# A change to a kernel

A Trainium2 kernel in Tile for eight cores. Each change is traced through the code before it is run; then its result is given, and at the end why.

## The inputs

From the reference program:

~~~python
kernel_name = 'mk_adaln_d2_jaxref_r8_20d611'
~~~

The reference program's inputs, by name, type and shape, before any split over the cores:

~~~text
L0_attn_x: bfloat16 [8, 256, 256]
L0_attn_Wq: bfloat16 [256, 256]
L0_attn_Wk: bfloat16 [256, 64]
L0_attn_Wv: bfloat16 [256, 64]
L0_attn_Wo: bfloat16 [256, 256]
L0_ffn_W1: bfloat16 [1024, 256]
L0_ffn_W2: bfloat16 [256, 1024]
L0_ffn_W3: bfloat16 [1024, 256]
L0_c: bfloat16 [8, 256]
L0_wmod: bfloat16 [256, 1536]
L1_attn_Wq: bfloat16 [256, 2048]
L1_attn_bq: bfloat16 [2048]
L1_attn_Wk: bfloat16 [256, 128]
L1_attn_bk: bfloat16 [128]
L1_attn_Wv: bfloat16 [256, 128]
L1_attn_bv: bfloat16 [128]
L1_attn_Wo: bfloat16 [2048, 256]
L1_attn_bo: bfloat16 [256]
L1_ffn_gate_w: bfloat16 [16, 256]
L1_ffn_w13: bfloat16 [16, 352, 256]
L1_ffn_w2: bfloat16 [16, 256, 176]
L1_ffn_sw13: bfloat16 [704, 256]
L1_ffn_sw2: bfloat16 [256, 352]
L1_c: bfloat16 [8, 256]
L1_wmod: bfloat16 [256, 1536]
~~~

## The kernel

This version passes the check below. Parts that the changes do not touch are left out, as marked.

~~~python
import contextlib
import numpy as np
import ml_dtypes
from concourse import mybir
import concourse.bass as bass
BF = mybir.dt.bfloat16
F32 = mybir.dt.float32
ALU = mybir.AluOpType
ACTF = mybir.ActivationFunctionType
AX = mybir.AxisListType
SOLO = False
FALLBACK = True
# ... lines 13 to 18 stand in the diff
    return {"L0_attn_x": (b, None, None), "L0_c": (b, None), "L1_c": (b, None)}
def _consts():
    p = np.arange(128)
    t = np.arange(256)
    theta = (1.0 / 10000.0 ** (np.arange(0, 8, 2, dtype=np.float32) / 8)).astype(np.float32)
    ang = t[None, :].astype(np.float32) * theta[p % 4][:, None]
    cs = np.concatenate([np.cos(ang), np.sin(ang)], axis=1).astype(np.float32)
    ident = np.eye(128)
    had = np.array([[(-1.0) ** bin(i & j).count("1") for j in range(128)] for i in range(128)])
    tri = np.where(t[None, :128] >= p[:, None], 0.0, -30000.0)
    hsel = (p[:, None] // 8 == np.arange(16)[None, :]).astype(np.float32)
    cb = np.concatenate([ident, had, tri, hsel, np.zeros((128, 112))], axis=1).astype(ml_dtypes.bfloat16)
    rep = np.zeros((64, 2, 4, 128), np.float32)
    for m in range(2):
        for j in range(4):
            for gg in range(4):
# ... lines 35 to 37 left out
def kernel(tc, ins, outs):
    nc = tc.nc
    V, S, G, T = nc.vector, nc.scalar, nc.gpsimd, nc.tensor
# ... lines 41 to 45 left out
    with contextlib.ExitStack() as es:
        es.enter_context(nc.allow_non_contiguous_dma(reason="small transposed vectors"))
        sb = es.enter_context(tc.sbuf_pool(name="sb", bufs=1))
        wk = es.enter_context(tc.sbuf_pool(name="wk", bufs=3))
        at = es.enter_context(tc.sbuf_pool(name="at", bufs=10))
        pp = es.enter_context(tc.psum_pool(name="pp", bufs=6))
        dr = es.enter_context(tc.tile_pool(name="dr", bufs=1, space=bass.MemoryType.DRAM))
        shared = {}
        def bank(dt=F32, name="bk"):
            if dt in shared:
                return shared[dt]
            return pp.tile([128, 512 if dt == F32 else 1024], dt, tag="b", name=name)
        def cbank(name):
            return pp.tile([128, 512], F32, tag="c", bufs=2, name=name)
# ... lines 60 to 64 left out
        wm = [sb.tile([128, 2, 1536], BF, name=f"wm{l}") for l in range(2)]
        wmd = [ins[f"L{l}_wmod"].rearrange("(k p) n -> p k n", p=128) for l in range(2)]
# ... lines 67 to 72 left out
        D = nc.sync.dma_start
        DT = nc.sync.dma_start_transpose
        D(out=x[:], in_=ins["L0_attn_x"][0].rearrange("(i p) d -> p i d", p=128))
        D(out=cT[:, 0, :], in_=ins["L0_c"].rearrange("o (k p) -> p (o k)", p=128))
        D(out=wkk[:], in_=ins["L0_attn_Wk"].rearrange("(k p) n -> p k n", p=128))
        D(out=wm[0][:, :, 0:512], in_=wmd[0][:, :, 0:512])
        D(out=wq[:], in_=ins["L0_attn_Wq"].rearrange("(k p) n -> p k n", p=128))
        D(out=cb[:], in_=cb_d[:, :])
        D(out=cs[:], in_=cs_d[:, :].rearrange("p (a t) -> p a t", a=2))
        D(out=rep[:], in_=rep_d[:, :].rearrange("p (a n) -> p a n", a=8))
        D(out=wv[:], in_=ins["L0_attn_Wv"].rearrange("(k p) n -> p k n", p=128))
        D(out=wm[0][:, :, 512:1536], in_=wmd[0][:, :, 512:1536])
        w2t = sb.tile([128, 8, 256], BF, name="w2t")
        DT(out=w2t[:], in_=ins["L0_ffn_W2"][:, :])
        ident, had, tri, hsel = cb[:, 0:128], cb[:, 128:256], cb[:, 256:384], cb[:, 384:400]
        wo0 = sb.tile([128, 2, 256], BF, name="wo0")
        D(out=wo0[:], in_=ins["L0_attn_Wo"].rearrange("(k p) n -> p k n", p=128))
# ... lines 90 to 100 stand in the diff
        D(out=wv1[:], in_=ins["L1_attn_Wv"].rearrange("(k p) n -> p k n", p=128))
        bcol = sb.tile([128, 2], BF, name="bcol")
        D(out=bcol[:, 0:1], in_=ins["L1_attn_bk"].rearrange("(p o) -> p o", o=1))
        D(out=bcol[:, 1:2], in_=ins["L1_attn_bv"].rearrange("(p o) -> p o", o=1))
        brow = sb.tile([1, 256], BF, name="brow")
        D(out=brow[:], in_=ins["L1_attn_bo"].rearrange("(o n) -> o n", o=1))
        w2n = sb.tile([128, 16, 2, 176], BF, name="w2n")
        D(out=w2n[:], in_=ins["L1_ffn_w2"].rearrange("e (p k) i -> p e (k i)", k=2).rearrange("p e (k i) -> p e k i", k=2))
# ... lines 109 to 111 left out
        for f in range(2):
            for s_ in range(2):
                D(out=w13d[f, s_], in_=w13s[f, s_])
        sw2n = sb.tile([128, 2, 384], BF, name="sw2n")
        D(out=sw2n[:, :, 0:352], in_=ins["L1_ffn_sw2"].rearrange("(p k) i -> p k i", k=2))
# ... lines 117 to 129 left out
        zt = sb.tile([128, 512], BF, name="zt")
        V.memset(zt[:], 0.0)
# ... lines 132 to 134 left out
        G.memset(vaug[:], 1.0)
        cw = sb.tile([128, 2, 128], BF, name="cw")
        G.memset(cw[:], 0.0)
        sx = sb.tile([128, 2, 18], F32, name="sx")
        G.memset(sx[:], 2.0)
        esel = sb.tile([128, 2, 128], BF, name="esel")
        G.memset(esel[:], 1.0)
        for f in range(2):
            ev = esel[:, f, :].rearrange("p (e i) -> p e i", i=16)
            G.affine_select(out=ev, in_=ev, pattern=[[1, 8], [0, 16]], compare_op=ALU.is_equal, fill=0.0, base=8 * f, channel_multiplier=-1)
# ... lines 145 to 151 stand in the diff
            S.activation(se[l][:], cT[:, l, :], ACTF.Exp, scale=-1.0)
        def silu_hi(l):
            V.tensor_scalar(se[l][:], se[l][:], 1.0, None, op0=ALU.add)
            V.reciprocal(se[l][:], se[l][:])
            V.tensor_tensor(scp[:, l, :, 0], cT[:, l, :], se[l][:], op=ALU.mult)
        def silu_lo(l):
            V.tensor_tensor(scf[l][:], cT[:, l, :], se[l][:], op=ALU.mult)
            V.tensor_tensor(scp[:, l, :, 1], scf[l][:], scp[:, l, :, 0], op=ALU.subtract)
        def mod_mm(l, halves, gates):
            ps = bank(name="mc")
            for half in halves:
                for a in range(2):
                    seg = (0, 1, 3, 4)[half * 2 + a]
                    for m in range(2):
                        c = half * 4 + a * 2 + m
                        for k in range(2):
                            T.matmul(ps[:, c:c + 1], wm[l][:, k, seg * 256 + m * 128:seg * 256 + m * 128 + 128], scp[:, l, k, 0:1], start=(k == 0), stop=(k == 1))
            if gates:
                for a in range(2):
                    for m in range(2):
                        for k in range(2):
                            o = (2, 5)[a] * 256 + m * 128
                            c = 8 + (a * 2 + m) * 2
                            T.matmul(ps[:, c:c + 2], wm[l][:, k, o:o + 128], scp[:, l, k, :], start=(k == 0), stop=(k == 1))
            return ps
        def mod_ev(l, halves, ps):
            for half in halves:
                V.tensor_copy(mcol[l][:, 2 * half, :], ps[:, 4 * half:4 * half + 2])
                V.tensor_scalar(mcol[l][:, 2 * half + 1, :], ps[:, 4 * half + 2:4 * half + 4], 1.0, None, op0=ALU.add)
        def gate_ev(l, ps):
            gl = sb.tile([128, 4], F32, name=f"gl{l}")
            g = sb.tile([128, 4], F32, name=f"g{l}")
            pv = ps[:, 8:16].rearrange("p (c h) -> p c h", h=2)
            ga = sb.tile([128, 4], F32, name=f"ga{l}")
            gg = sb.tile([128, 4], F32, name=f"gg{l}")
            gh = sb.tile([128, 2, 4], BF, name=f"gh{l}")
            V.tensor_copy(gl[:], pv[:, :, 1])
            V.tensor_tensor(g[:], pv[:, :, 0], gl[:], op=ALU.add)
            V.scalar_tensor_tensor(out=ga[:], in0=g[:], scalar=-1.0, in1=g[:], op0=ALU.mult, op1=ALU.max)
            V.tensor_scalar(gg[:], g[:], 0.0, 2.0, op0=ALU.is_ge, op1=ALU.mult)
            V.tensor_scalar(ga[:], ga[:], 0.25, None, op0=ALU.max)
# ... lines 193 to 198 stand in the diff
            for c in range(4):
                for h in range(2):
                    T.matmul(ps[:, c * 128:(c + 1) * 128], gh[:, h, c:c + 1].to_broadcast([128, 128]), ident, start=(h == 0), stop=(h == 1))
            return ps
        class LN:
            def __init__(self, xt, l, half, name):
                self.xt, self.l, self.half = xt, l, half
                self.hT = sb.tile([128, 2, 256], BF, name=name)
# ... lines 207 to 210 left out
            def stat(self, *ii):
                sts = []
                for i in ii:
                    st = wk.tile([128, 6], F32, name="st")
                    V.bn_stats(st[:], self.xt[:, i, :])
                    sts.append(st)
                for i, st in zip(ii, sts):
                    V.bn_aggr(self.mv[i][:], st[:])
            def rstd(self, *ii):
                for i in ii:
                    S.activation(self.rs[i][:], self.mv[i][:, 1:2], ACTF.Ln, bias=epsc[:, 0:1])
                for i in ii:
                    S.activation(self.rs[i][:], self.rs[i][:], ACTF.Exp, scale=-0.5)
            def norm(self, i):
                V.tensor_scalar(self.xn[:, i, :], self.xt[:, i, :], self.mv[i][:, 0:1], self.rs[i][:, 0:1], op0=ALU.subtract, op1=ALU.mult)
            def trans(self, i, alloc=True):
                if alloc:
                    self.tp[i] = [bank(BF, name="lnt"), bank(BF, name="lnt")]
                for k in range(2):
                    T.transpose(self.tp[i][k][:, k * 128:(k + 1) * 128], self.xn[:, i, k * 128:(k + 1) * 128], ident)
# ... lines 231 to 238 left out
        ctxp = [cbank(name=f"ctx{i}") for i in range(2)]
        def zero(b):
            T.matmul(b[:], zt[:, 0:128], zt[:], start=True, stop=True, skip_group_check=True)
        def fill(n, w=224):
            for _ in range(n):
                T.matmul(ctxp[1][:, 288:288 + w], zt[:, 0:128], zt[:, 0:w], start=False, stop=True, skip_group_check=True)
# ... lines 245 to 268 left out
        mps = mod_mm(0, (0,), False)
# ... lines 270 to 277 left out
        hT = ln.hT
# ... lines 279 to 286 left out
        qr = sb.tile([128, 2, 256], BF, name="qr")
        qu = sb.tile([128, 2, 2, 256], BF, name="qu")
        kx = sb.tile([128, 2, 4, 256], BF, name="kx")
        def q_mm(m):
            ps = bank(name="qps")
            for a, w in enumerate((wq, wqr)):
                for k in range(2):
                    T.matmul(ps[:, a * 256:(a + 1) * 256], w[:, k, m * 128:(m + 1) * 128], hT[:, k, :], start=(k == 0), stop=(k == 1))
            return ps
        def q_rope(m, ps):
            V.tensor_tensor(qu[:, m], ps[:].rearrange("p (a t) -> p a t", a=2), cs[:], op=ALU.mult)
            V.tensor_tensor(qr[:, m, :], qu[:, m, 0, :], qu[:, m, 1, :], op=ALU.add)
        def kx_mm(m, jp):
            ps = bank(name="kxp")
            for jj in range(2):
                T.matmul(ps[:, jj * 256:(jj + 1) * 256], rep[:, m * 4 + jp * 2 + jj, :], kr[:], start=True, stop=True)
            return ps
        def kx_ev(m, jp, ps, act):
# ... lines 305 to 311 stand in the diff
                T.matmul(vps[:, i * 64:(i + 1) * 64], hT[:, k, i * 128:(i + 1) * 128], wv[:, k, :], start=(k == 0), stop=(k == 1))
# ... lines 313 to 318 stand in the diff
        def scores(b):
# ... lines 320 to 334 stand in the diff
            P = at.tile([128, 512], BF, name="P")
            S.activation(P[:], sbank[b][gg][:], ACTF.Exp, scale=isq)
            Pt[b, gg] = P
        def av(b):
            m, sub = batches[b]
            for gg in range(4):
                g, P = m * 4 + gg, Pt[b, gg]
                for jj in range(2 if sub < 2 else 4):
                    h = g * 4 + (2 * sub + jj if sub < 2 else jj)
                    o = slice(h * 9, h * 9 + 9)
                    if sub < 2:
                        T.matmul(ctxp[0][:, o], P[:, jj * 256:jj * 256 + 128], vaug[:, 0, g, :], start=False, stop=True, skip_group_check=True)
                        T.matmul(ctxp[1][:, o], P[:, jj * 256 + 128:jj * 256 + 256], vaug[:, 0, g, :], start=False, stop=True, skip_group_check=True)
                    else:
                        T.matmul(ctxp[1][:, o], P[:, jj * 128:jj * 128 + 128], vaug[:, 1, g, :], start=False, stop=True, skip_group_check=True)
        def wo_sum(h0, h1):
            for h in range(h0, h1):
# ... lines 352 to 361 stand in the diff
        G.tensor_scalar(hadn[:], had, -1.0, None, op0=ALU.mult)
        G.tensor_tensor(ksq[:], kr[:], kr[:], op=ALU.mult)
# ... lines 364 to 390 stand in the diff
            for f in range(2):
# ... lines 392 to 435 stand in the diff
        cn = sb.tile([128, 2, 256], BF, name="cn")
        ctxT = sb.tile([128, 2, 256], BF, name="ctxT")
        x1 = sb.tile([128, 2, 256], F32, name="x1")
        rdt = [sb.tile([128, 32], F32, name=f"rdt{i}") for i in range(2)]
        ln1 = LN(x1, 0, 1, "h1")
        def ctx_norm(i):
            cv = ctxp[i][:, 0:288].rearrange("p (h d) -> p h d", d=9)
            V.reciprocal(rdt[i][:], cv[:, :, 8])
            V.tensor_tensor(cn[:, i].rearrange("p (h d) -> p h d", d=8), cv[:, :, 0:8], rdt[i][:].unsqueeze(2).to_broadcast([128, 32, 8]), op=ALU.mult)
        def ctx_tr(i, act):
            tp = bank(BF, name="ctp")
            for k in range(2):
                T.transpose(tp[:, k * 128:(k + 1) * 128], cn[:, i, k * 128:(k + 1) * 128], ident)
            (S.copy if act else V.tensor_copy)(ctxT[:, :, i * 128:(i + 1) * 128], tp[:, 0:256].rearrange("p (k t) -> p k t", k=2))
        def ctx_wo(i):
            op = bank(name="op")
# ... lines 452 to 476 stand in the diff
            T.matmul(ps[:], had, cur[:, 2 * q:2 * q + 2, :], start=True, stop=False)
            T.matmul(ps[:], hadn[:] if sgn else had, cur[:, 4 + 2 * q:6 + 2 * q, :], start=False, stop=True)
            return ps
# ... lines 480 to 494 stand in the diff
            shared[F32], shared[BF] = bank(name="fb"), bank(BF, name="fbb")
            kf = sb.tile([128, 2, 256], BF, name="kf")
            for m in range(2):
                V.tensor_tensor(kf[:, m, :], kx[:, m, 0, :], kx[:, m, 1, :], op=ALU.add)
                V.tensor_tensor(kf[:, m, :], kf[:, m, :], kx[:, m, 2, :], op=ALU.add)
                V.tensor_tensor(kf[:, m, :], kf[:, m, :], kx[:, m, 3, :], op=ALU.add)
            vrep = sb.tile([128, 2, 256], BF, name="vrep")
            for i in range(2):
                V.tensor_copy(vrep[:, i, :].rearrange("p (g j d) -> p g j d", g=8, j=4), vaug[:, i, :, 0:8].unsqueeze(2).to_broadcast([128, 8, 4, 8]))
            hself = sb.tile([128, 16], F32, name="hself")
            V.tensor_copy(hself[:], hsel)
            with tc.For_i(0, 16, 1) as hh:
                for m in range(2):
                    qz = wk.tile([128, 256], BF, name="qz")
                    V.tensor_scalar(qz[:], qr[:, m, :], hself[:, bass.ds(hh, 1)], None, op0=ALU.mult)
                    for i in range(2):
# ... lines 511 to 514 left out
                        ss = wk.tile([128, 256], F32, name="ss")
                        V.tensor_copy(ss[:, 0:n], sp[:, 0:n])
                        G.affine_select(out=ss[:, 0:n], in_=ss[:, 0:n], pattern=[[-1, n]], compare_op=ALU.is_ge, fill=-3.0e38, base=128 * i, channel_multiplier=1)
                        mx = wk.tile([128, 4], F32, name="mx")
                        V.tensor_reduce(mx[:, 0:1], ss[:, 0:n], axis=AX.X, op=ALU.max)
                        V.tensor_scalar(mx[:, 1:2], mx[:, 0:1], -isq, None, op0=ALU.mult)
                        pe = wk.tile([128, 256], BF, name="pe")
                        S.activation(pe[:, 0:n], ss[:, 0:n], ACTF.Exp, scale=isq, bias=mx[:, 1:2], accum_out=mx[:, 2:3])
                        V.reciprocal(mx[:, 3:4], mx[:, 2:3])
                        tp = bank(BF, name="tp")
                        pt = wk.tile([128, 256], BF, name="pt")
                        cp = bank(name="cp")[:, 256:264]
                        for k in range(i + 1):
                            T.transpose(tp[:, k * 128:(k + 1) * 128], pe[:, k * 128:(k + 1) * 128], ident)
                        V.tensor_copy(pt[:, 0:n], tp[:, 0:n])
                        for k in range(i + 1):
                            T.matmul(cp, pt[:, k * 128:(k + 1) * 128], vrep[:, k, cols], start=(k == 0), stop=(k == i))
# ... lines 532 to 541 stand in the diff
            with tc.If(ok == 0):
                exact_attention()
        hT = ln1.hT
        a0 = sb.tile([128, 8, 256], BF, name="a0")
        def ffn_up(i, q):
            gp, up = bank(name="gp"), bank(name="up")
            for ps, w in ((gp, w1t), (up, w3t)):
                for mm in range(4):
                    m = 4 * q + mm
                    for k in range(2):
                        T.matmul(ps[:, mm * 128:(mm + 1) * 128], w[:, k, m * 128:(m + 1) * 128], hT[:, k, i * 128:(i + 1) * 128], start=(k == 0), stop=(k == 1))
            return gp, up
        def ffn_act(i, q, gu):
# ... lines 555 to 584 stand in the diff
        ln2 = LN(x2, 1, 0, "h2")
        def ffn_down(i):
            yp = cbank(name="yp")
            for k in range(8):
                T.matmul(yp[:, 0:256], a0[:, k, i * 128:(i + 1) * 128], w2h[:, k, :], start=(k == 0), stop=(k == 7))
            V.tensor_tensor(x2[:, i, :], yp[:, 0:256], x1[:, i, :], op=ALU.add)
            ln2.stat(i)
# ... lines 592 to 601 stand in the diff
        for i in range(2):
            ln2.evac(i, 0, True)
            ln2.evac(i, 1, False)
        hT = ln2.hT
        kT = sb.tile([128, 256], BF, name="kT")
        vT = sb.tile([128, 256], BF, name="vT")
        kvp = [bank(name="kvp") for _ in range(2)]
        for a, w in enumerate((wv1, wk1)):
            for k in range(2):
# ... lines 611 to 616 stand in the diff
        vwp = bank(name="vwp")
        for k in range(2):
# ... lines 619 to 624 stand in the diff
        rd1 = sb.tile([128, 2], F32, name="rd1")
        P1 = sb.tile([128, 2, 256], BF, name="P1")
        PT = sb.tile([128, 2, 2, 128], BF, name="PT")
        x3 = sb.tile([128, 2, 256], F32, name="x3")
        ln3 = LN(x3, 1, 1, "h3")
        for i in range(2):
            V.tensor_reduce(nm[:, i:i + 1], sp1[i][:, 0:256], axis=AX.X, op=ALU.max, negate=True)
            S.activation(P1[:, i, :], sp1[i][:, 0:256], ACTF.Exp, bias=nm[:, i:i + 1], accum_out=den1[:, i:i + 1])
        S.copy(vw[:].rearrange("p i d -> p (i d)"), vwp[:])
        for i in range(2):
            tp = bank(BF, name="p1t")
            for k in range(2):
# ... lines 637 to 642 stand in the diff
                T.matmul(ap[:, 0:256], PT[:, i, k, :], vw[:, k, :], start=(k == 0), stop=(k == 1))
# ... lines 644 to 652 stand in the diff
        A = sb.tile([128, 26, 256], BF, name="A", tag="big0")
        G.memset(A[96:128, 2, :], 0.0)
        hT = ln3.hT
        lg = bank(name="lg")
        for i in range(2):
            for k in range(2):
                T.matmul(lg[:, i * 16:(i + 1) * 16], hT[:, k, i * 128:(i + 1) * 128], gwt[:, k, :], start=(k == 0), stop=(k == 1))
# ... lines 660 to 662 left out
        V.tensor_reduce(gm[:], lgv, axis=AX.X, op=ALU.max, negate=True)
        for i in range(2):
            S.activation(sx[:, i, 0:16], lgv[:, i, :], ACTF.Exp, bias=gm[:, i:i + 1], accum_out=gsum[:, i:i + 1])
        S.preload_act_table_set("silu_and_others")
# ... lines 667 to 671 left out
        units = [([wsh(0), wsh(1)], None), ([wsh(2)], None)]
        for f in range(2):
            for j in range(0, 10, 2):
                units.append(([wex(f, j), wex(f, j + 1)], f))
# ... lines 676 to 682 stand in the diff
                        T.matmul(ps[0:t[1], a * 256:(a + 1) * 256], t[w][:, k], hT[:, k, :], start=(k == 0), stop=(k == 1))
            return gb_, ub_
        def unit_act(u, gu):
            tl, f = units[u]
            n, w = tl[0][1], 256 * len(tl)
            sg = wk.tile([128, 512], BF, name="sg2")
            S.activation(sg[0:n, 0:w], gu[0][0:n, 0:w], ACTF.Silu)
            d = tl[1][0] - tl[0][0] if len(tl) > 1 else 1
            dst = A[0:n, tl[0][0]:tl[0][0] + d + 1:d, :] if len(tl) > 1 else A[0:n, tl[0][0]:tl[0][0] + 1, :]
# ... lines 692 to 705 stand in the diff
                T.matmul(yps[i][:, 0:256], A[:, idx, i * 128:(i + 1) * 128], w, start=(cnt[i] == 0), stop=(cnt[i] == 24))
                cnt[i] += 1
        NU = len(units)
        gus = [unit_mm(0), unit_mm(1)]
# ... lines 710 to 716 left out
        V.tensor_tensor(rp[:, :, 0:16], sx[:, :, 0:16], rp[:, :, 0:16], op=ALU.subtract)
        V.tensor_reduce(ws[:], rp[:, :, 0:16], axis=AX.X, op=ALU.add)
        V.scalar_tensor_tensor(out=ws[:], in0=gsum[:], scalar=1e-20, in1=ws[:], op0=ALU.mult, op1=ALU.add)
        V.reciprocal(ws[:], ws[:])
        V.tensor_tensor(cw[:, :, 0:16], rp[:, :, 0:16], ws[:].unsqueeze(2).to_broadcast([128, 2, 16]), op=ALU.mult)
        ctp2 = bank(BF, name="ctp2")
        for i in range(2):
            T.transpose(ctp2[:, i * 128:(i + 1) * 128], cw[:, i, :], ident)
        cTT = sb.tile([128, 256], BF, name="cTT")
        V.tensor_copy(cTT[:], ctp2[:, 0:256])
        unit_act(0, gus[0])
        gus.append(unit_mm(2))
        Cp = bank(name="Cp")
        for f in range(2):
# ... lines 731 to 742 stand in the diff
            y_mm(1, u)
        for u in range(NU - 2, NU):
            y_mm(0, u)
        for u in range(2, NU):
            y_mm(1, u)
        obs = [sb.tile([128, 256], BF, name=f"ob{i}") for i in range(2)]
        for i in range(2):
            yt = wk.tile([128, 256], F32, name="yt")
            V.tensor_tensor(yt[:].rearrange("q (p k) -> q k p", k=2), yps[i][:, 0:256].rearrange("q (k p) -> q k p", k=2), gbr[1].rearrange("q (p k) -> q k p", k=2), op=ALU.mult)
# ... lines 752 to 763 stand in the diff
                with tc.collective(replica_groups=[list(range(8))], shared_outs=[every[:]], sems=1) as cc:
                    (recv,) = cc.sems
                    cc.remote_dma_broadcast_einops(every[:], obs[i][:], remote_sem=recv, repeat="R p f -> S p R f")
                    cc.wait_inc(recv, 16, acquire=[every[:]])
                nc.sync.dma_start(out=outs[0].rearrange("r (i p) d -> i p r d", p=128)[i], in_=every[:])
~~~

## The check

Each version is built for the chip and then run in the instruction-level simulator with its race detector on. The run must end, and the outputs must be finite and agree with the reference within bounds. A version can fail by a data race, a semaphore race, a deadlock, NaN or inf, wrong values, a read of memory that it has not written, or a refusal by the build. The simulator fills memory that was never written with NaN and refuses most reads of bytes that still belong to an earlier tile. Tile gives a tile its slot at its first write; tiles of one tag take their slots in the order in which the code first writes them, while other ready work may be reordered; a deadlock over slots is found when the kernel is built.

## Change 1, to the kernel above

~~~diff
--- before.py
+++ after.py
@@ -13,6 +13,7 @@
 SAFE_BOUND = 2.0 * np.sqrt(8.0) * 60.0
 EPS = 1e-5
 WARM = 12
+POOL_UNITS = (3, 6, 8)
 OK_ENGINES = mybir.ALL_ENGINES
 def input_shard_spec():
     b = ("core_a", "core_b", "hbm")
@@ -90,11 +91,11 @@
         D(out=cT[:, 1, :], in_=ins["L1_c"].rearrange("o (k p) -> p (o k)", p=128))
         wo1 = sb.tile([128, 16, 256], BF, name="wo1", tag="big2")
         D(out=wo1[:], in_=ins["L1_attn_Wo"].rearrange("(h p) n -> p h n", p=128))
+        D(out=wm[1][:], in_=wmd[1])
         w1t = sb.tile([128, 2, 1024], BF, name="w1t")
         DT(out=w1t[:], in_=ins["L0_ffn_W1"][:, :])
         w3t = sb.tile([128, 2, 1024], BF, name="w3t")
         DT(out=w3t[:], in_=ins["L0_ffn_W3"][:, :])
-        D(out=wm[1][:], in_=wmd[1])
         wk1 = sb.tile([128, 2, 128], BF, name="wk1")
         wv1 = sb.tile([128, 2, 128], BF, name="wv1")
         D(out=wk1[:], in_=ins["L1_attn_Wk"].rearrange("(k p) n -> p k n", p=128))
@@ -145,7 +146,7 @@
         G.memset(sw2n[:, :, 352:384], 0.0)
         scp = sb.tile([128, 2, 2, 2], BF, name="scp")
         mcol = [sb.tile([128, 4, 2], F32, name=f"mcol{l}") for l in range(2)]
-        gbr = [sb.tile([128, 256], F32, name="gbr0"), None]
+        gbr = [None, None]
         scf = [sb.tile([128, 2], F32, name=f"scf{l}") for l in range(2)]
         se = [sb.tile([128, 2], F32, name=f"se{l}") for l in range(2)]
         def silu_exp(l):
@@ -193,6 +194,22 @@
             V.scalar_tensor_tensor(out=gg[:], in0=gg[:], scalar=1.0, in1=ga[:], op0=ALU.subtract, op1=ALU.mult)
             V.tensor_copy(gh[:, 0, :], gg[:])
             V.tensor_tensor(gh[:, 1, :], gg[:], gh[:, 0, :], op=ALU.subtract)
+            return gh
+        def gate_ev_pool(l, ps):
+            t = [sb.tile([128, 4], F32, name=f"gp{l}{n}") for n in range(4)]
+            gh = sb.tile([128, 2, 4], BF, name=f"gh{l}")
+            pv = ps[:, 8:16].rearrange("p (c h) -> p c h", h=2)
+            G.tensor_tensor(t[0][:], pv[:, :, 0], pv[:, :, 1], op=ALU.add)
+            G.tensor_scalar(t[1][:], t[0][:], 0.0, 2.0, op0=ALU.is_ge, op1=ALU.mult)
+            G.tensor_scalar(t[1][:], t[1][:], -1.0, None, op0=ALU.add)
+            G.tensor_tensor(t[2][:], t[0][:], t[1][:], op=ALU.mult)
+            G.tensor_scalar(t[2][:], t[2][:], 0.25, None, op0=ALU.max)
+            G.tensor_tensor(t[3][:], t[2][:], t[1][:], op=ALU.mult)
+            G.tensor_copy(gh[:, 0, :], t[3][:])
+            G.tensor_tensor(gh[:, 1, :], t[3][:], gh[:, 0, :], op=ALU.subtract)
+            for half in range(2):
+                G.tensor_copy(mcol[l][:, 2 * half, :], ps[:, 4 * half:4 * half + 2])
+                G.tensor_scalar(mcol[l][:, 2 * half + 1, :], ps[:, 4 * half + 2:4 * half + 4], 1.0, None, op0=ALU.add)
             return gh
         def gate_bc(gh):
             ps = bank(name="gbc")
@@ -305,7 +322,6 @@
             o = kx[:, m, 2 * jp:2 * jp + 2, :].rearrange("p j t -> p (j t)")
             (S.copy if act else V.tensor_copy)(o, ps[:])
         qp = q_mm(0)
-        silu_lo(0)
         vps = bank(name="vps")
         for i in range(2):
             for k in range(2):
@@ -313,6 +329,11 @@
         kp = kx_mm(0, 0)
         kx_ev(0, 0, kp, True)
         q_rope(0, qp)
+        kp = kx_mm(0, 1)
+        kx_ev(0, 1, kp, False)
+        qp = q_mm(1)
+        q_rope(1, qp)
+        silu_lo(0)
         S.copy(vaug[:, :, :, 0:8], vps[:, 0:128].rearrange("p (i g d) -> p i g d", i=2, g=8))
         batches = [(0, 0), (0, 1), (1, 0), (1, 1), (0, 2), (1, 2)]
         sbank, Pt = {}, {}
@@ -320,15 +341,17 @@
             m, sub = batches[b]
             sps = [bank(name="sp") for _ in range(4)]
             nj = 2 if sub < 2 else 4
-            for gg in range(4):
-                T.matmul(sps[gg][:].rearrange("p (j t) -> p j t", j=nj)[:, :, 0:128], ident, tri.unsqueeze(1).to_broadcast([128, nj, 128]), start=True, stop=False, skip_group_check=True)
-            for jj in range(2 if sub < 2 else 4):
-                for gg in range(4):
-                    r = slice(32 * gg, 32 * gg + 32)
-                    if sub < 2:
-                        T.matmul(sps[gg][:, jj * 256:(jj + 1) * 256], kx[r, m, 2 * sub + jj, 0:128], qr[r, m, :], start=False, stop=True, skip_group_check=True)
-                    else:
-                        T.matmul(sps[gg][:, jj * 128:(jj + 1) * 128], kx[r, m, jj, 128:256], qr[r, m, 128:256], start=False, stop=True, skip_group_check=True)
+            for half in range(2):
+                gs = (2 * half, 2 * half + 1)
+                for gg in gs:
+                    T.matmul(sps[gg][:].rearrange("p (j t) -> p j t", j=nj)[:, :, 0:128], ident, tri.unsqueeze(1).to_broadcast([128, nj, 128]), start=True, stop=False, skip_group_check=True)
+                for jj in range(nj):
+                    for gg in gs:
+                        r = slice(32 * gg, 32 * gg + 32)
+                        if sub < 2:
+                            T.matmul(sps[gg][:, jj * 256:(jj + 1) * 256], kx[r, m, 2 * sub + jj, 0:128], qr[r, m, :], start=False, stop=True, skip_group_check=True)
+                        else:
+                            T.matmul(sps[gg][:, jj * 128:(jj + 1) * 128], kx[r, m, jj, 128:256], qr[r, m, 128:256], start=False, stop=True, skip_group_check=True)
             sbank[b] = sps
         def soft(b, gg):
             m, sub = batches[b]
@@ -352,10 +375,9 @@
                 for i in range(2):
                     T.matmul(ctxp[i][:, 384:512], ident, wo1[:, h, i * 128:(i + 1) * 128], start=False, stop=True, skip_group_check=True)
         scores(0)
-        kp = kx_mm(0, 1)
-        kx_ev(0, 1, kp, False)
-        qp = q_mm(1)
-        q_rope(1, qp)
+        for m in range(2):
+            kp = kx_mm(1, m)
+            kx_ev(1, m, kp, False)
         qsq = sb.tile([128, 2, 256], BF, name="qsq")
         ksq = sb.tile([64, 256], BF, name="ksq")
         hadn = sb.tile([128, 128], BF, name="hadn")
@@ -364,27 +386,63 @@
         G.tensor_tensor(qsq[:], qr[:], qr[:], op=ALU.mult)
         for gg in range(4):
             soft(0, gg)
-        kp = kx_mm(1, 0)
-        kx_ev(1, 0, kp, False)
         scores(1)
+        fill(4)
         mps = mod_mm(0, (1,), True)
+        mod_ev(0, (1,), mps)
+        gh = gate_ev(0, mps)
         av(0)
-        kp = kx_mm(1, 1)
-        kx_ev(1, 1, kp, False)
         for gg in range(4):
             soft(1, gg)
-        mod_ev(0, (1,), mps)
-        gh = gate_ev(0, mps)
         scores(2)
+        wo_sum(0, 4)
+        av(1)
         gbc = gate_bc(gh)
-        wo_sum(0, 6)
-        av(1)
         wo0g = sb.tile([128, 2, 256], BF, name="wo0g")
-        V.tensor_copy(gbr[0][:], gbc[:, 256:512])
+        gbb = sb.tile([128, 256], BF, name="gbb")
+        V.tensor_copy(gbb[:], gbc[:, 256:512])
         V.tensor_tensor(wo0g[:], wo0[:], gbc[:, 0:256].unsqueeze(1).to_broadcast([128, 2, 256]), op=ALU.mult)
+        silu_exp(1)
+        for gg in range(4):
+            soft(2, gg)
+        silu_hi(1)
+        silu_lo(1)
         w2g = sb.tile([128, 8, 256], BF, name="w2g", tag="big1")
-        V.tensor_tensor(w2g[:], w2t[:], gbr[0][:].unsqueeze(1).to_broadcast([128, 8, 256]), op=ALU.mult)
+        V.tensor_tensor(w2g[:], w2t[:], gbb[:].unsqueeze(1).to_broadcast([128, 8, 256]), op=ALU.mult)
         cur = w2g
+        nmx = sb.tile([128, 2], F32, name="nmx")
+        nmb = sb.tile([128, 2], BF, name="nmb")
+        scores(3)
+        nps = bank(name="nps")
+        for m in range(2):
+            for i in range(2):
+                c = (m * 2 + i) * 16
+                T.matmul(nps[:, c:c + 16], qsq[:, m, i * 128:(i + 1) * 128], hsel, start=True, stop=True)
+        for i in range(2):
+            T.matmul(nps[:, 64 + i * 8:72 + i * 8], ksq[:, i * 128:(i + 1) * 128], hsel[0:64, 0:8], start=True, stop=True)
+        wo_sum(4, 7)
+        av(2)
+        fill(1)
+        V.tensor_reduce(nmx[:, 0:1], nps[:, 0:64], axis=AX.X, op=ALU.max)
+        V.tensor_reduce(nmx[:, 1:2], nps[:, 64:80], axis=AX.X, op=ALU.max)
+        V.tensor_copy(nmb[:], nmx[:])
+        def fwht(s, E):
+            nxt = sb.tile([128, 8, 256], BF, name=f"fw{s}", tag=("big0", "fw1")[s])
+            d = 1 << s
+            cv = cur[:].rearrange("p (a two b) n -> p a two b n", two=2, b=d)
+            nv = nxt[:].rearrange("p (a two b) n -> p a two b n", two=2, b=d)
+            E.tensor_tensor(nv[:, :, 0], cv[:, :, 0], cv[:, :, 1], op=ALU.add)
+            E.tensor_tensor(nv[:, :, 1], cv[:, :, 0], cv[:, :, 1], op=ALU.subtract)
+            return nxt
+        cur = fwht(0, V)
+        cur = fwht(1, V)
+        for gg in range(4):
+            soft(3, gg)
+        scores(4)
+        mps = mod_mm(1, (0, 1), True)
+        mraw = sb.tile([128, 16], F32, name="mraw")
+        V.tensor_copy(mraw[:], mps[:, 0:16])
+        gh = gate_ev_pool(1, mraw)
         for k in range(2):
             src = w2n[:, :, k, :].rearrange("p (f e) (j i) -> p f j e i", f=2, i=16)
             dst = w2p[:, k].rearrange("p (f j) (e i) -> p f j e i", f=2, i=16)
@@ -392,44 +450,7 @@
                 G.tensor_copy(dst[:, f], src[:, f])
             DT(out=w2tt[:, k], in_=w2p[:, k].rearrange("p t c -> p (t c)"))
             DT(out=sw2t[:, k], in_=sw2n[:, k])
-        silu_exp(1)
-        for gg in range(4):
-            soft(2, gg)
-        silu_hi(1)
-        silu_lo(1)
-        nps = bank(name="nps")
-        for m in range(2):
-            for i in range(2):
-                c = (m * 2 + i) * 16
-                T.matmul(nps[:, c:c + 16], qsq[:, m, i * 128:(i + 1) * 128], hsel, start=True, stop=True)
-        for i in range(2):
-            T.matmul(nps[:, 64 + i * 8:72 + i * 8], ksq[:, i * 128:(i + 1) * 128], hsel[0:64, 0:8], start=True, stop=True)
-        nmx = sb.tile([128, 2], F32, name="nmx")
-        nmb = sb.tile([128, 2], BF, name="nmb")
-        V.tensor_reduce(nmx[:, 0:1], nps[:, 0:64], axis=AX.X, op=ALU.max)
-        V.tensor_reduce(nmx[:, 1:2], nps[:, 64:80], axis=AX.X, op=ALU.max)
-        V.tensor_copy(nmb[:], nmx[:])
-        scores(3)
-        wo_sum(6, 12)
-        av(2)
-        for s in range(2):
-            nxt = sb.tile([128, 8, 256], F32 if s < 1 else BF, name=f"fw{s}", tag=("big0", "fw1")[s])
-            d = 1 << s
-            cv = cur[:].rearrange("p (a two b) n -> p a two b n", two=2, b=d)
-            nv = nxt[:].rearrange("p (a two b) n -> p a two b n", two=2, b=d)
-            V.tensor_tensor(nv[:, :, 0], cv[:, :, 0], cv[:, :, 1], op=ALU.add)
-            V.tensor_tensor(nv[:, :, 1], cv[:, :, 0], cv[:, :, 1], op=ALU.subtract)
-            cur = nxt
-        for gg in range(4):
-            soft(3, gg)
-        nrow = bank(name="nrow")
-        for c in range(2):
-            T.matmul(nrow[0:1, c * 128:(c + 1) * 128], nmb[:, c:c + 1], ident, start=True, stop=True)
-        nr2 = sb.tile([1, 2], F32, name="nr2")
-        V.tensor_reduce(nr2[:], nrow[0:1, 0:256].rearrange("p (c t) -> p c t", c=2), axis=AX.X, op=ALU.max)
-        scores(4)
-        wo_sum(12, 16)
-        mps = mod_mm(1, (0, 1), True)
+        wo_sum(7, 9)
         av(3)
         okf = sb.tile([1, 1], F32, name="okf")
         oki = sb.tile([1, 1], mybir.dt.int32, name="oki")
@@ -452,25 +473,25 @@
             for k in range(2):
                 T.matmul(op[:, 0:256], ctxT[:, k, i * 128:(i + 1) * 128], wo0g[:, k, :], start=(k == 0), stop=(k == 1))
             V.tensor_tensor(x1[:, i, :], op[:, 0:256], x[:, i, :], op=ALU.add)
-        V.tensor_tensor(okf[:], nr2[:, 0:1], nr2[:, 1:2], op=ALU.add)
-        V.tensor_scalar(oki[:], okf[:], SAFE_BOUND, None, op0=ALU.is_le)
         ctx_norm(0)
+        nr2 = sb.tile([1, 2], F32, name="nr2")
         for gg in range(4):
             soft(4, gg)
-        mod_ev(1, (0, 1), mps)
-        gh = gate_ev(1, mps)
         scores(5)
+        nrow = bank(name="nrow")
+        for c in range(2):
+            T.matmul(nrow[0:1, c * 128:(c + 1) * 128], nmb[:, c:c + 1], ident, start=True, stop=True)
+        wo_sum(9, 16)
         ctx_tr(0, False)
-        gbc = gate_bc(gh)
         gar = sb.tile([128, 512], F32, name="gar")
         gbr[1] = gar[:, 256:512]
         wo1g = sb.tile([128, 256], BF, name="wo1g")
         bog = sb.tile([1, 256], BF, name="bog")
+        V.tensor_reduce(nr2[:], nrow[0:1, 0:256].rearrange("p (c t) -> p c t", c=2), axis=AX.X, op=ALU.max)
+        V.tensor_tensor(okf[:], nr2[:, 0:1], nr2[:, 1:2], op=ALU.add)
+        V.tensor_scalar(oki[:], okf[:], SAFE_BOUND, None, op0=ALU.is_le)
         av(4)
         ctx_wo(0)
-        ln1.stat(0)
-        V.tensor_copy(gar[:], gbc[:])
-        G.tensor_tensor(bog[:], brow[:], gar[0:1, 0:256], op=ALU.mult)
         w2h = sb.tile([128, 8, 256], BF, name="w2h")
         def had_mm(q, sgn):
             ps = bank(name="hp")
@@ -480,15 +501,12 @@
         def had_ev(q, sgn, ps):
             o = 2 * q + 4 * sgn
             S.activation(w2h[:, o:o + 2, :].rearrange("p a n -> p (a n)"), ps[:], ACTF.Copy, scale=1.0 / 32.0)
-        h00 = had_mm(0, 0)
         for gg in range(4):
             soft(5, gg)
-        ln1.rstd(0)
         av(5)
+        ctx_norm(1)
+        h00 = had_mm(0, 0)
         h01 = had_mm(0, 1)
-        ctx_norm(1)
-        ln1.norm(0)
-        ln1.trans(0)
         had_ev(0, 0, h00)
         had_ev(0, 1, h01)
         def exact_attention():
@@ -532,10 +550,6 @@
                         V.tensor_scalar(cn[:, i, cols], cp, mx[:, 3:4], None, op0=ALU.mult)
             ctx_tr(0, True)
             ctx_wo(0)
-            ln1.stat(0)
-            ln1.rstd(0)
-            ln1.norm(0)
-            ln1.trans(0, False)
             shared.clear()
         if FALLBACK:
             ok = nc.values_load(oki[0:1, 0:1], min_val=0, max_val=1, skip_runtime_bounds_check_because="is_le yields 0 or 1", engines=OK_ENGINES)
@@ -555,30 +569,35 @@
             sg = wk.tile([128, 512], BF, name="sg")
             S.activation(sg[:], gu[0][:], ACTF.Silu)
             V.tensor_tensor(a0[:, 4 * q:4 * q + 4, i * 128:(i + 1) * 128], sg[:].rearrange("p (a t) -> p a t", a=4), gu[1][:].rearrange("p (a t) -> p a t", a=4), op=ALU.mult)
-        ctx_tr(1, True)
+        ctx_tr(1, False)
+        ln1.stat(0)
+        ln1.rstd(0)
+        ctx_wo(1)
+        h10 = had_mm(1, 0)
+        had_ev(1, 0, h10)
+        ln1.norm(0)
+        ln1.trans(0)
+        ln1.stat(1)
+        ln1.rstd(1)
         ln1.evac(0, 0, False)
         ln1.evac(0, 1, False)
-        ctx_wo(1)
-        for i in range(2):
-            V.tensor_tensor(wo1g[:, i * 128:(i + 1) * 128], ctxp[i][:, 384:512], gar[:, i * 128:(i + 1) * 128], op=ALU.mult)
-        h10 = had_mm(1, 0)
-        had_ev(1, 0, h10)
+        S.preload_act_table_set("silu_and_others")
+        h11 = had_mm(1, 1)
         gu00 = ffn_up(0, 0)
-        ln1.stat(1)
-        ln1.rstd(1)
-        S.preload_act_table_set("silu_and_others")
         ln1.norm(1)
+        wos = sb.tile([128, 256], F32, name="wos")
+        for i in range(2):
+            V.tensor_copy(wos[:, i * 128:(i + 1) * 128], ctxp[i][:, 384:512])
+        ln1.trans(1)
         gu01 = ffn_up(0, 1)
-        ln1.trans(1)
         ln1.evac(1, 0, False)
         ln1.evac(1, 1, False)
+        had_ev(1, 1, h11)
         ffn_act(0, 0, gu00)
         ffn_act(0, 1, gu01)
         gu10 = ffn_up(1, 0)
         ffn_act(1, 0, gu10)
         gu11 = ffn_up(1, 1)
-        h11 = had_mm(1, 1)
-        had_ev(1, 1, h11)
         ffn_act(1, 1, gu11)
         S.preload_act_table_set("natural_log_exp_and_others")
         x2 = sb.tile([128, 2, 256], F32, name="x2")
@@ -592,10 +611,20 @@
             ln2.rstd(i)
         ffn_down(0)
         ffn_down(1)
+        gbc = gate_bc(gh)
+        S.copy(gar[:], gbc[:])
+        G.tensor_tensor(bog[:], brow[:], gar[0:1, 0:256], op=ALU.mult)
         ln2.norm(0)
+        V.tensor_tensor(wo1g[:], wos[:], gar[:, 0:256], op=ALU.mult)
         ln2.norm(1)
+        lfb = cbank(name="lfb")
+        def fillL(n, w=224):
+            for _ in range(n):
+                T.matmul(lfb[:, 0:w], zt[:, 0:128], zt[:, 0:w], start=True, stop=True, skip_group_check=True)
+        fillL(6)
         ln2.trans(0)
         ln2.trans(1)
+        fillL(4)
         bcf = sb.tile([128, 2], F32, name="bcf")
         V.tensor_scalar(bcf[:, 0:1], bcol[:, 0:1], 1.0 / 128.0, None, op0=ALU.mult)
         V.tensor_copy(bcf[:, 1:2], bcol[:, 1:2])
@@ -611,6 +640,7 @@
                 T.matmul(kvp[a][:, 0:256], w[:, k, :], hT[:, k, :], start=(k == 0), stop=(k == 1))
         V.tensor_scalar(vT[:], kvp[0][:, 0:256], bcf[:, 1:2], None, op0=ALU.add)
         S.activation(kT[:], kvp[1][:, 0:256], ACTF.Identity, scale=1.0 / 128.0, bias=bcf[:, 0:1])
+        fillL(4)
         sp1 = [bank(name="sp1") for _ in range(2)]
         for i in range(2):
             T.matmul(sp1[i][:, 0:256], vT[:, i * 128:(i + 1) * 128], kT[:], start=True, stop=True)
@@ -619,6 +649,7 @@
             o = vwp[:, k * 256:(k + 1) * 256]
             T.matmul(o, vT[:, k * 128:(k + 1) * 128], wo1g[:], start=True, stop=False)
             T.matmul(o, orow[:], bog[:], start=False, stop=True)
+        fillL(6)
         vw = sb.tile([128, 2, 256], BF, name="vw")
         nm = sb.tile([128, 2], F32, name="nm")
         den1 = sb.tile([128, 2], F32, name="den1")
@@ -637,6 +668,7 @@
                 T.transpose(tp[:, k * 128:(k + 1) * 128], P1[:, i, k * 128:(k + 1) * 128], ident)
             V.tensor_copy(PT[:, i], tp[:, 0:256].rearrange("p (k t) -> p k t", k=2))
             V.reciprocal(rd1[:, i:i + 1], den1[:, i:i + 1])
+        fillL(2)
         for i in range(2):
             ap = bank(name="ap")
             for k in range(2):
@@ -644,9 +676,11 @@
             V.scalar_tensor_tensor(out=x3[:, i, :], in0=ap[:, 0:256], scalar=rd1[:, i:i + 1], in1=x2[:, i, :], op0=ALU.mult, op1=ALU.add)
         ln3.stat(0, 1)
         ln3.rstd(0, 1)
+        fillL(12)
         for i in range(2):
             ln3.norm(i)
             ln3.trans(i)
+            fillL(2)
         for i in range(2):
             ln3.evac(i, 0, True)
             ln3.evac(i, 1, False)
@@ -676,7 +710,7 @@
         units.insert(len(units), ([wex(0, 10), wex(1, 10)], 2))
         C = sb.tile([128, 2, 256], BF, name="C")
         def unit_mm(u):
-            gb_, ub_ = bank(name="mg"), bank(name="mu")
+            gb_, ub_ = (cbank("mg"), cbank("mu")) if u == 2 else (bank(name="mg"), bank(name="mu"))
             for ps, w in ((gb_, 2), (ub_, 3)):
                 for a, t in enumerate(units[u][0]):
                     for k in range(2):
@@ -692,14 +726,19 @@
             na = len(tl)
             if f is None:
                 V.tensor_tensor(dst, sg[0:n, 0:w].rearrange("p (a t) -> p a t", a=na), gu[1][0:n, 0:w].rearrange("p (a t) -> p a t", a=na), op=ALU.mult)
-            else:
-                su = wk.tile([128, 512], BF, name="su")
-                V.tensor_tensor(su[:], sg[:], gu[1][:], op=ALU.mult)
-                cc_ = C[:] if f == 2 else C[:, f:f + 1, :].to_broadcast([128, 2, 256])
-                V.tensor_tensor(dst, su[:].rearrange("p (a t) -> p a t", a=na), cc_, op=ALU.mult)
-        yps = [cbank(name=f"y{i}") for i in range(2)]
+                return None
+            su = wk.tile([128, 512], BF, name="su")
+            V.tensor_tensor(su[:], sg[:], gu[1][:], op=ALU.mult)
+            cc_ = C[:] if f == 2 else C[:, f:f + 1, :].to_broadcast([128, 2, 256])
+            def fin():
+                E = G if u in POOL_UNITS else V
+                E.tensor_tensor(dst, su[:].rearrange("p (a t) -> p a t", a=na), cc_, op=ALU.mult)
+            return fin
+        yps = []
         cnt = [0, 0]
         def y_mm(i, u):
+            while len(yps) <= i:
+                yps.append(cbank(name="y"))
             for t in units[u][0]:
                 idx = t[0]
                 w = sw2t[:, :, idx, :] if idx < 3 else w2tt[:, :, idx - 3, :]
@@ -731,12 +770,15 @@
             T.matmul(Cp[:, f * 256:(f + 1) * 256], esel[:, f, :], cTT[:], start=True, stop=True)
         unit_act(1, gus[1])
         S.copy(C[:].rearrange("p f t -> p (f t)"), Cp[:])
-        unit_act(2, gus[2])
+        fin = unit_act(2, gus[2])
         for u in range(3, NU):
             gu = unit_mm(u)
-            unit_act(u, gu)
+            fin2 = unit_act(u, gu)
+            fin()
+            fin = fin2
             if u >= 5:
                 y_mm(0, u - 5)
+        fin()
         for u in range(NU - 5, NU - 2):
             y_mm(0, u)
         for u in range(0, 2):
@@ -752,12 +794,9 @@
             V.tensor_tensor(obs[i][:], yt[:], x3[:, i, :], op=ALU.add)
         ms.__exit__(None, None, None)
         if SOLO:
-            for i in range(2):
-                nc.gpsimd.dma_start(out=outs[0][0, i * 128:(i + 1) * 128, :], in_=obs[i][:])
-            for r, tt in enumerate((x1, x2, x3)):
-                nc.gpsimd.dma_start(out=outs[0][r+1].rearrange("(i p) d -> p i d", p=128), in_=tt[:])
-            nc.gpsimd.dma_start(out=outs[0][4].rearrange("(i p) d -> p i d", p=128)[:, :, 0:128], in_=cw[:])
-            nc.gpsimd.dma_start(out=outs[0][5].rearrange("(i p) d -> p i d", p=128), in_=hT[:])
+            for r in range(8):
+                for i in range(2):
+                    nc.sync.dma_start(out=outs[0][r, i * 128:(i + 1) * 128, :], in_=obs[i][:])
         else:
             for i in range(2):
                 every = sb.tile([128, 8, 256], BF, name=f"every{i}", tag=("big2", "fw1")[i])
~~~

### Trace

**Step 1. Hunks in order.**
- `POOL_UNITS` is new. The `wm[1]` load moves ahead of the two `DT` loads.
- `gbr[0]` becomes None. `gate_ev_pool` adds four fp32 tiles and writes `gh1` and `mcol[1]` on Pool.
- `silu_lo(0)`, `kx_mm(0,1)` and `q_mm(1)` change place.
- `scores` opens its banks in two halves.
- The attention pipeline is reordered. `gbb` replaces `gbr0` in bf16, `fw0` becomes bf16, and `mraw` copies the modulation bank.
- `nrow`, `okf` and `oki` move later. The `ln1` work moves behind the If.
- `wos` saves `ctxp[i][:, 384:512]`. `gar`, `bog` and `wo1g` move behind `ffn_down`.
- `lfb` (tag "c") and `fillL` are new.
- Unit 2 uses "c" banks, `fin` defers the last multiply, and `yps` is created lazily. The SOLO branch is dead.

**Step 2. Early inputs.** Does `scores(0)` read written data? Batch 0 is (0,0): it reads `kx[r, 0, 0..1]` and `qr[r, 0]`. `kx_ev(0, 0, ...)` and `q_rope(0, qp)` precede it. Batch 1 reads j 2 and 3, from `kx_ev(0, 1, ...)`. Batch 2 is m=1, written by the new `for m in range(2)` loop after `scores(0)`. There `kx_mm(1, m)` uses m as jp, so both j pairs are filled. `qsq` reads all of `qr`, and `q_rope(1, qp)` is now earlier. `mod_mm(0, (1,), True)` needs both halves of `scp[:, 0]`, and `silu_lo(0)` is before it. `silu_lo(1)` precedes `mod_mm(1, ...)`.

**Step 3. The split in `scores`.** For half 0, banks 0 and 1 get the `start=True` ident matmul and then the row-tile matmuls; half 1 repeats this with banks 2 and 3. Row tile gg writes only `sps[gg]`, so no two row tiles share a bank. The full-bank ident write covers `j*(512/nj) + 0:128`; the other columns had their bits cleared and are overwritten. For nj=4 all 512 columns are covered. The sums are the old ones.

**Step 4. Context banks.** `fill` writes `ctxp[1][:, 288:512]` with `start=False` from zero operands. Over 384:512 it adds zero to the wo sum. The ranges `wo_sum(0,4)`, `(4,7)`, `(7,9)`, `(9,16)` cover each head once. `ctx_norm(0)` follows `av(3)`, the last batch with sub<2; `ctx_norm(1)` follows `av(5)`.

**Step 5. Slots of tag "b", six banks.**
- `scores(0)` holds 4, each `kx_mm` makes 5 and is evacuated, `soft` frees the four.
- `scores(1)` plus `mps` is 5; `scores(2)` plus `gbc` is 5; `scores(3)` plus `nps` is 5; `scores(4)` plus `mps` is 5, freed by the `mraw` copy.
- `scores(5)` plus `nrow` is 5, and `ctp` makes 6. The `ctxT` copy frees one, the `nr2` reduce another, and `op` makes 5.
- `h00` and `h01` are evacuated before the If, which then takes two.

After the If, `ln1.trans(0)` takes two and `evac(0, ...)` frees them. Then `h11` makes 1, `gu00` 3, `ln1.trans(1)` 5, and `gu01` needs two more: 7 against 6. Does that lock? The seventh bank is the `up` of `gu01`. Its wait is met by `ln1.evac(1, ...)` or `had_ev(1, 1, h11)`. Those stand later in the code, but depend only on `trans(1)` and `had_mm(1, 1)`, issued to TensorE earlier, and run on other engines. Neither needs `gu01`. Ready work may be scheduled ahead, so the wait is finite; it costs time and makes no cycle.

**Step 6. Slots of tag "c", two banks.** The order is ctxp0, ctxp1, two `yp`, `lfb`, `mg`, `mu`, y0, y1. The last reads of `ctxp` are `ctx_norm` and the `wos` copies, ahead of `ffn_down(0)`. `lfb` waits for a `yp`, freed by the x2 add. `mg` and `mu` need the second `yp` slot and `lfb`; the last `fillL(2)` is in the ln3 loop, before `unit_mm(2)`. y0 is first written at u=5, after `unit_act(2, gus[2])` read both banks. y1 follows. No owner waits on a later one. `lfb` has no reader, so its content does not matter.

**Step 7. `gate_ev_pool`.** Can Pool see PSUM here? The call passes `mraw`, an SBUF tile copied by `V.tensor_copy(mraw[:], mps[:, 0:16])`, so no. `mod_mm(1, (0, 1), True)` writes columns 0..7 and 8..15, all sixteen. With g=-0.1: t1 = 0-1 = -1, t2 = max(0.1, 0.25) = 0.25, t3 = -0.25. The Vector form gives (0-1)*0.25, the same. `mcol[1]` gets a copy for even slots and +1 for odd slots, as `mod_ev` does. Each core reads its own partitions.

**Step 8. The If.** Removing `ln1.stat(0)` through `trans(0, False)` from `exact_attention` is sound only if they come later. After the If stand `ln1.stat(0)`, `rstd(0)`, `norm(0)` and `trans(0)`, so they see whichever `x1[:, 0]` was written last. `cn[:, 1]` is written by `ctx_norm(1)` before the If and perhaps rewritten inside; `ctx_tr(1, False)` follows. `oki` is written before `values_load`.

**Step 9. Moved gate of layer 1.** `gbr[1] = gar[:, 256:512]` is only a view; the bytes come from `S.copy(gar[:], gbc[:])`. Readers `bog`, `wo1g` and `yt` come later. `wos` has both halves before `wo1g`. Both `ln1.rstd` calls precede the silu preload, and `ln2.rstd` follows the natural-log preload.

**Step 10. `fin`.** Trip u=3: `unit_act(3)` returns fin2, then fin of unit 2 runs. At u=5, units up to 4 are finished and `y_mm(0, 0)` runs. At u=12, unit 11 is finished and `y_mm(0, 7)` runs; the trailing `fin()` ends unit 12 before `y_mm(0, 8)`. Two `su` tiles are live against three buffers. `u`, `dst`, `su` and `cc_` are locals of each call, so nothing is rebound. Units 3, 6 and 8 multiply on Pool with SBUF operands only. Units 0 and 1 return None and are not called. The body of `wex` is left out.

**Step 11. Precision and space.** `gbb` and `fw0` in bf16 add two roundings of about 2^-9 to values that were already rounded to bf16 as `w2g`, `fw1` and `w2h`. The gate's sign is decided before, in fp32. A routing choice could move only near a tie. In bytes, `gbr0` (1024) goes; `gbb` 512, `wos` 1024 and about 130 small bytes come. `fw0` shrinks inside "big0", whose A needs 13312.

**Step 12. Weighing.** No printed line yields a stale read or a cycle. The riskiest new access is `gu01` asking for a seventh bank; it is closed by `ln1.evac(1, ...)`, which depends on nothing after `trans(1)`. The remaining risk is the added bf16 rounding against unseen bounds. The forecast is that this version would pass.

Verdict before the run: it passes the check (chance of passing: 82 in 100).

### Result

The version passed the check.

## Why change 1 passed

A near version deadlocked:

~~~text
concourse.bass_interp.DeadlockException: Deadlock detected!
Tile yp_1038 (needed by I-1039, InstMatmult from kernel.py::593) is waiting for a slot of tag 'c' of pool 'pp' (bufs=2); all of that tag's slots are held by ctx0_195, ctx1_196.
If the tiles on a line above must be live at the same time, raise bufs= for their tag or give some of them another tag.
Core 0, ins I-1040, InstMatmult from kernel.py::593 deadlocked waiting for instruction I-1039, InstMatmult from kernel.py::593 to start in instruction I-1040
Core 0, ins I-1041, InstMatmult from kernel.py::593 deadlocked waiting for instruction I-1040, InstMatmult from kernel.py::593 to start in instruction I-1041
[cut]
~~~

From that version to this one (the hunks that bear on the fault; 6 others are left out):

~~~diff
--- before.py
+++ after.py
@@ -569,4 +586,7 @@
         gu00 = ffn_up(0, 0)
         ln1.norm(1)
+        wos = sb.tile([128, 256], F32, name="wos")
+        for i in range(2):
+            V.tensor_copy(wos[:, i * 128:(i + 1) * 128], ctxp[i][:, 384:512])
         ln1.trans(1)
         gu01 = ffn_up(0, 1)
@@ -597,7 +612,9 @@
         ffn_down(0)
         ffn_down(1)
+        gbc = gate_bc(gh)
+        S.copy(gar[:], gbc[:])
+        G.tensor_tensor(bog[:], brow[:], gar[0:1, 0:256], op=ALU.mult)
         ln2.norm(0)
-        for i in range(2):
-            V.tensor_tensor(wo1g[:, i * 128:(i + 1) * 128], ctxp[i][:, 384:512], gar[:, i * 128:(i + 1) * 128], op=ALU.mult)
+        V.tensor_tensor(wo1g[:], wos[:], gar[:, 0:256], op=ALU.mult)
         ln2.norm(1)
         lfb = cbank(name="lfb")
~~~

The tightest place is tag "c", which has two slots. `ctxp` holds both until its last reader has run, and `ffn_down(0)` needs one for `yp`. Here the wo sums leave PSUM early: `V.tensor_copy(wos[:, i * 128:(i + 1) * 128], ctxp[i][:, 384:512])` stands after `ln1.norm(1)`, before either `ffn_down`. The later `wo1g` multiply reads `wos` in SBUF, so `gar` may come late without holding a bank.

In the near version that multiply read `ctxp[i][:, 384:512]` itself, after both `ffn_down` calls and `ln2.norm(0)`. The message names the wait: `yp_1038` waits for a slot of tag 'c', held by `ctx0_195, ctx1_196`. Likely the freeing read stood on Vector behind the x2 add and `ln2` work, which need `yp`; the part of the message shown does not print that Vector instruction.

The deciding rule is the message's: all slots of the tag are held by tiles not yet released. The code fixes `bufs=2`. The deadlock gives no program, so nothing reached a chip.

The seventh "b" bank wanted by `gu01` differs: no printed Vector instruction between that request and `ln1.evac(1, ...)` needs `gu01`.

The trace in hindsight. Step 6 decided it: "The last reads of `ctxp` are `ctx_norm` and the `wos` copies, ahead of `ffn_down(0)`". Recounted: 4+3+2+7 = 16 heads; NU = 2+10+1 = 13; seven "b" banks at `gu01`.

Step 12 ranks `gu01` as riskiest, while the near run shows the `ctxp` release was the sharper edge. Step 5 rests on the left-out body of `evac` and on "Ready work may be scheduled ahead", which the near run shows is not enough where the freeing read likely stands behind a blocked instruction on its engine. Step 10 notes that `wex` is left out. The pass settles, for the simulator, the `gu01` wait and the doubt about bf16 rounding in steps 11 and 12.

To carry over. When a reader of a PSUM tile is moved later and the engine's order is fixed, check that the tile's last read does not fall behind work on its engine that needs another tile of the same tag while all slots of that tag are held; copying the data to SBUF first releases the slot if that copy is the tile's last access, with no later read or write of it.
